# A change to a kernel

A Trainium2 kernel in raw Bass. Each change is traced through the code before it is run; then its result is given, and at the end why.

## The inputs

From the reference program:

~~~python
kernel_name = 'mk_gnn_ffn_d2_gnn_r16_1f936d'
~~~

The reference program's inputs, by name, type and shape:

~~~text
x: float32 [625, 512]
src: int32 [20000]
dst: int32 [20000]
L0_gnn_W_conv: float32 [512, 128]
L0_gnn_b_conv: float32 [128]
L0_gnn_W_lin: float32 [128, 512]
L0_gnn_b_lin: float32 [512]
L0_ffn_Wa: float32 [3, 160, 160]
L0_ffn_ba: float32 [3, 160]
L0_ffn_Ws: float32 [3, 160, 160]
L0_ffn_bs: float32 [3, 160]
L1_gnn_W: float32 [3, 512, 512]
L1_gnn_b: float32 [3, 512]
L1_ffn_Wr: float32 [15, 512]
L1_ffn_br: float32 [15]
L1_ffn_W1: float32 [16, 512, 2048]
L1_ffn_b1: float32 [16, 2048]
L1_ffn_W2: float32 [16, 2048, 512]
L1_ffn_b2: float32 [16, 512]
~~~

## The kernel

This version passes the check below. Parts that the changes do not touch are left out, as marked.

~~~python
from contextlib import ExitStack
import numpy as np
import concourse.bass as bass
from concourse import mybir
F32 = mybir.dt.float32
BF16 = mybir.dt.bfloat16
F16 = mybir.dt.float16
I32 = mybir.dt.int32
U32 = mybir.dt.uint32
ALU = mybir.AluOpType
ACT = mybir.ActivationFunctionType
AX = mybir.AxisListType
N_NODES, DIM, N_EDGES = 625, 512, 20000
NCH = 5
NC = N_NODES // NCH
KD = DIM // 128
HALF = (N_NODES + 1) // 2
NPAD = 2 * HALF
HALVES = ((0, HALF), (HALF, N_NODES))
EPS = 1e-5
RING = 4
GROUP = RING * NC
EG = N_EDGES // GROUP
LAST = NC + 2
SW = NPAD + 2
DW = NC + 1
ACT_D = 2
GE = 160
GM, GT = 128, GE - 128
CASES = 4
NT = CASES + 1
NF = 5
RESULT = 100
NE, HID = 16, 2048
MH = HID // 128
SA, SB_ = 64, 32
ROWS = SA + SB_
FIXED = 2
MORE = (N_NODES - 1) // SA
MAX_PAIRS = NE // 2 + -(-MORE // 2)
TAB = 2 * MAX_PAIRS
ROUND = 12582912.0
FREE_BANKS = ((0, 1), (2, 5), (3, 4), (6, 7))
def build(nc, x, src, dst, Wconv, bconv, Wlin, blin, Wa, ba, Ws, bs, Wg, bg, Wr, br, W1, b1, W2, b2, out):
    ctx = ExitStack()
    with ctx:
        ctx.enter_context(nc.allow_non_contiguous_dma(reason="small bias columns"))
        def sb(name, shape, dt=F32):
            return ctx.enter_context(nc.sbuf_tensor(name, shape, dt))
        def sem(name):
            return ctx.enter_context(nc.semaphore(name))
# ... lines 52 to 54 left out
        xn = sb("xn", [128, NCH, DIM])
        XT = sb("XT", [128, 4 * NPAD])
        H = sb("H", [128, NCH * DIM])
        FB = sb("FB", [128, 4 * NPAD])
        C = sb("C", [128, NCH, NPAD])
        G = sb("G", [128, KD * DIM])
        ident = sb("ident", [128, 128])
# ... lines 62 to 67 left out
        iota = sb("iota", [128, NPAD], F16)
# ... lines 69 to 88 left out
        P = ctx.enter_context(nc.psum_tensor("P", [128, 8, 512], F32))
        sqd = H[:, 1512:1512 + ACT_D * DW // 2].bitcast(BF16).rearrange("p (r n) -> p r n", r=ACT_D)
        S = H[:, 0:RING * SW // 2].bitcast(BF16).rearrange("p (r n) -> p r n", r=RING)
        D = H[:, RING * SW // 2:RING * (SW + DW) // 2].bitcast(BF16).rearrange("p (r n) -> p r n", r=RING)
# ... lines 93 to 114 left out
        def ffn_features(layer, t):
            if t < CASES:
                return (FB if layer else XT)[:, t * N_NODES:(t + 1) * N_NODES]
            return H[:, layer * N_NODES:(layer + 1) * N_NODES]
        def ffn_group(g):
            layer, h, t = g // (2 * NT), g // NT % 2, g % NT
            return (layer, t) + HALVES[h]
        bg2_b = FB[:, 0:DIM]
        fold = FB[:, DIM:DIM + 16]
        lgT = FB[:, 640:640 + N_NODES]
        wr_nat = XT[0:15, 1280:1280 + DIM]
        h_sb = H[:, 0:3 * DIM].rearrange("p (t n) -> p t n", t=3)
        xT = [H[:, 1536 + b * KD * SA:1536 + (b + 1) * KD * SA].rearrange("p (k s) -> p k s", k=KD) for b in range(2)]
        xTB = H[:, 2048:2048 + KD * SB_].rearrange("p (k s) -> p k s", k=KD)
        hT = FB[:, 0:MH * SA].rearrange("p (m s) -> p m s", m=MH)
        hTB = FB[:, MH * SA:MH * ROWS].rearrange("p (m s) -> p m s", m=MH)
        y_sb = XT[:, 1024:1280]
        y_sbB = XT[:, 1280:1280 + DIM]
        sel = XT[:, 1792:1792 + NCH * SA].rearrange("p (c s) -> p c s", c=NCH)
        selB = XT[:, 0:NCH * SB_].rearrange("p (c s) -> p c s", c=NCH)
        b1_nat = G[0:4 * NE, 0:DIM]
        b1T = G[:, 512:768]
        bT = [G[:, 768 + b * MH:768 + (b + 1) * MH] for b in range(2)]
        b2_sb = G[0:NE, 1024:1024 + DIM]
        bsel = G[0:NE, 1536:1536 + SA]
        maps = C[:, :, :].rearrange("p c n -> p (c n)")
        key_row, slot_of, slot_ofB = (maps[:, i * NPAD:i * NPAD + N_NODES] for i in range(3))
        part, part64, part32, part_t = (small[:, 756 + i:757 + i] for i in range(4))
        def sv(at, *dims):
            n = int(np.prod(dims))
            v = small[:, at:at + n]
            names = " ".join(f"d{i}" for i in range(len(dims)))
            if len(dims) > 1:
                v = v.rearrange(f"p ({names}) -> p {names}", **{f"d{i}": d for i, d in enumerate(dims)})
            return v
        leaf = sv(150, NCH, NE)
        keys = sv(716, NCH)
        oh16 = small[:, 230:230 + NCH * NE // 2].bitcast(BF16).rearrange("p (c e) -> p c e", e=NE)
        s_edges, s_x, s_wconv, s_blin, s_cols = (sem(n) for n in ("edges_in", "x_in", "wconv_in", "blin_in", "cols_in"))
# ... lines 154 to 173 left out
        s_fTz = sem("inputs_cleared")
        s_sel, s_selB = sem("tile_selector_ready"), sem("more_selector_ready")
        s_y3c, s_wint = sem("ffn_out_copied"), sem("win_tail_copied")
        s_xsum = sem("x1_plus_norm")
        s_gh, s_ghc, s_ga, s_gac, s_x3 = (sem(n) for n in ("gnn_h", "gnn_h_copied", "gnn_agg", "gnn_agg_copied", "x3_ready"))
        s_lg, s_oh, s_rank, s_table = (sem(n) for n in ("logits", "onehot16", "ranks", "table_ready"))
        s_wrz, s_fold, s_lgT, s_lgc = (sem(n) for n in ("router_cleared", "fold_ready", "logits_by_feature", "logits_copied"))
        s_b2, s_b1, s_b1T, s_b1Tc = (sem(n) for n in
            ("b2_in", "b1_in", "b1_transposed", "b1_copied"))
        s_krow, s_slot, s_bsel, s_comb, s_add = (sem(n) for n in
            ("key_rows", "slot_map_ready", "bias_selector_ready", "rows_combined", "rows_added"))
        s_xT, s_xTc = sem("tile_transposed"), sem("tile_copied")
        s_h, s_hc, s_hT, s_gelu, s_l2 = (sem(n) for n in ("hidden_bank", "hidden_copied", "hidden_transposed", "gelu_done", "expert_out"))
        s_bTc, s_ycp, s_w1u = sem("tile_bias_copied"), sem("y_copied"), sem("w1_rows_used")
        s_xTB, s_xTBc, s_hB, s_hBc, s_hTB, s_geluB, s_l2B = (sem(n) for n in ("more_transposed",
            "more_copied", "more_hidden", "more_hidden_copied", "more_hidden_transposed", "more_gelu", "more_out"))
        s_fin, s_out = sem("final_ready"), sem("out_stored")
        block = ctx.enter_context(nc.Block())
        ALL_CHUNKS = ((0, NCH),)
        LAST_CHUNKS = ((0, 3), (3, 4), (4, 5))
        def rows16(n):
            return ((0, n // 16 * 16), (n // 16 * 16, n))
        n_ffnw = [0]
        @block.sync
        def _(sp):
# ... lines 199 to 236 left out
            for b in range(2):
                for k in range(KD):
                    sp.dma_start(w1_sb[b][:, k, :], W1[b, k * 128:(k + 1) * 128, :]).then_inc(s_w1[b], 16)
                for q in range(4):
                    sp.dma_start(w2_sb[b][:, 4 * q:4 * q + 4, :],
                                 W2[b, q * DIM:(q + 1) * DIM, :].rearrange("(p m) n -> p m n", p=128)).then_inc(s_w2[b][q], 16)
            sp.wait_ge(s_blk, NCH)
            sp.dma_start(blin_b[0:NC, :], blin.rearrange("(a n) -> a n", a=1).to_broadcast([NC, DIM])).then_inc(s_blin, 16)
            sp.wait_ge(s_h0, 2)
            sp.dma_start(wlin, Wlin).then_inc(s_wlin, 16)
            sp.wait_ge(s_y3, 3)
            for l in range(3):
                if l:
                    sp.wait_ge(s_gh, NCH * l)
                sp.dma_start(Gw, Wg[l].rearrange("(k p) n -> p k n", p=128)).then_inc(s_gw, 16)
                if l == 0:
                    sp.dma_start(bg2_b[0:NC, :], bg[2:3, :].to_broadcast([NC, DIM])).then_inc(s_bg2, 16)
            sp.wait_ge(s_gh, NCH * 3)
            sp.dma_start(b1_nat, b1.rearrange("e (q n) -> (e q) n", q=4)).then_inc(s_b1, 16)
            sp.dma_start(b2_sb, b2).then_inc(s_b2, 16)
            sp.wait_ge(s_table, 1)
            last = sp.value_load(npairs_t[0:1, 0:1], min_val=NE // 2 - 1, max_val=MAX_PAIRS - 1)
            with sp.Fori(0, last) as p:
                for b in range(2):
                    done = 2 * p + b + 1
                    e = sp.value_load(tab[0:1, bass.ds(done + 1, 1)], min_val=0, max_val=NE - 1)
                    for k in range(KD):
                        if k < KD - 1:
                            sp.wait_ge(s_w1u, (done - 1) * (KD - 1) + k + 1)
                        else:
                            sp.wait_ge(s_h, done * 2)
                        sp.dma_start(w1_sb[b][:, k, :], W1[bass.ds(e, 1), k * 128:(k + 1) * 128, :].rearrange("a p n -> (a p) n")).then_inc(s_w1[b], 16)
                    for q in range(4):
                        sp.wait_ge(s_l2, 4 * (done - 1) + q + 1)
                        sp.dma_start(w2_sb[b][:, 4 * q:4 * q + 4, :],
                                     W2[bass.ds(e, 1), q * DIM:(q + 1) * DIM, :].rearrange("a (p m) n -> p (a m) n", p=128)).then_inc(s_w2[b][q], 16)
            for c in range(NCH):
                sp.wait_ge(s_fin, c + 1)
# ... lines 275 to 278 left out
        def _(pool):
            n = [0]
            def link(ins):
                n[0] += 1
                ins.then_inc(s_pool, 1)
                pool.wait_ge(s_pool, n[0])
            nc.gpsimd.iota(iota_i[:, :], pattern=[[1, NPAD]], base=0, channel_multiplier=0).then_inc(s_iota, 1)
            nc.gpsimd.iota(part_i, pattern=[[0, 1]], base=0, channel_multiplier=1)
            nc.gpsimd.iota(rev_i, pattern=[[0, NCH * 4], [-1, 16]], base=16, channel_multiplier=0).then_inc(s_rev, 1)
            nc.gpsimd.memset(wnat[:, 4, :], 0.0)
            nc.gpsimd.memset(w3_T[:, :, :], 0.0).then_inc(s_wz, 1)
# ... lines 290 to 304 left out
            pool.wait_ge(s_fTc, 1)
            nc.gpsimd.tensor_tensor(xs[0:NC, :, :], xs[0:NC, :, :], xn[0:NC, :, :], ALU.add).then_inc(s_xsum, 1)
        @block.scalar
        def _(act):
            batch_no = [0]
            def sqrt_var(batches=ALL_CHUNKS):
                for first, end in batches:
                    batch_no[0] += 1
                    act.wait_ge(s_var, batch_no[0])
                    nc.scalar.activation(rstd[0:NC, first:end], rstd[0:NC, first:end], ACT.Sqrt).then_inc(s_std, 1)
            tp_no = [0]
            def copy_chunk(c, bank):
                tp_no[0] += 1
                act.wait_ge(s_tp, tp_no[0])
                nc.scalar.activation(XTn[:, :, c * NC:(c + 1) * NC], P[:, bank, 0:KD * NC].rearrange("p (k n) -> p k n", k=KD),
                                     ACT.Copy).then_inc(s_tpc, 1)
            def copy_transposed(bank=0):
                for c in range(NCH):
                    copy_chunk(c, bank + c)
# ... lines 324 to 344 left out
            def into_c(t):
                b0, cols = 2 * (t % 3), slice(t * NC, (t + 1) * NC)
                act.wait_ge(s_turned, t + 1)
                nc.scalar.activation(C[0:NC, 0:4, cols], P[0:NC, b0, 0:4 * NC].rearrange("p (m n) -> p m n", m=4), ACT.Copy)
                nc.scalar.activation(C[0:NC, 4, cols], P[0:NC, b0 + 1, 0:NC], ACT.Copy).then_inc(s_A, 1)
            for t in range(NCH):
# ... lines 351 to 368 left out
                nc.scalar.activation(ct[t % 2][:, 0:GROUP], P[0:NC, b0, 0:GROUP], ACT.Copy, scale=dis_c[0:NC, t:t + 1])
                nc.scalar.activation(ct[t % 2][:, GROUP:N_NODES], P[0:NC, b0 + 1, 0:NC], ACT.Copy, scale=dis_c[0:NC, t:t + 1]).then_inc(s_ct, 1)
            into_c(3)
            copy_chunk(4, 6)
# ... lines 373 to 382 left out
            for g in range(1, 4 * NT, 2):
                layer, t, a, b = ffn_group(g)
                act.wait_ge(s_fm, g + 1)
                nc.scalar.activation(ffn_features(layer, t)[:, a:b], P[:, g % 8, 0:b - a], ACT.Relu,
                                     bias=(bf_c[:, t:t + 1] if layer else 0.0)).then_inc(s_fa, 1)
            act.wait_ge(s_y3, 2)
            nc.scalar.activation(y3T[:, HALF:N_NODES], P[0:2 * CASES, 5, 0:N_NODES - HALF], ACT.Identity, bias=b3_c[:, 0:1]).then_inc(s_y3c, 1)
            sqrt_var()
            copy_transposed()
# ... lines 392 to 407 left out
            last = act.value_load(npairs_t[0:1, 0:1], min_val=NE // 2 - 1, max_val=MAX_PAIRS - 1)
            def tile_out(p, b, end=False):
                i = 2 * p + b
                more = end and b == 0
# ... lines 412 to 427 left out
                if more:
                    act.wait_ge(s_l2B, 1)
                    for g in range(4):
                        nc.scalar.activation(y_sbB[g * SB_:(g + 1) * SB_, g * 128:(g + 1) * 128], P[g * SB_:(g + 1) * SB_, 5, 0:128], ACT.Copy)
                nc.scalar.activation(y_sb, P[:, 7, 0:256], ACT.Copy).then_inc(s_ycp, 1)
            with act.Fori(0, last) as p:
                for b in range(2):
# ... lines 435 to 438 left out
        def _(pe):
            def keep_warm(n, data, bank=7):
                for _ in range(n):
                    nc.tensor.matmul(P[:, bank, 0:DIM], ident[0:NC, :], data, start=True, stop=True)
# ... lines 443 to 456 left out
            def count_block(t):
# ... lines 458 to 465 left out
                with pe.Fori(0, length) as u:
                    for j in range(RING):
# ... lines 468 to 472 left out
                        nc.tensor.matmul(P[0:NC, b0 + 1, 0:LAST], hot, S[0:NC, j, GROUP:GROUP + LAST],
                                         start=False, stop=False, skip_group_check=True).then_inc(s_used, 1)
                w = GROUP - t * NC
                nc.tensor.matmul(P[0:NC, b0, 0:4 * NC], ident16, loops[0:NC, w:w + 4 * NC], start=False, stop=True, skip_group_check=True)
                nc.tensor.matmul(P[0:NC, b0 + 1, 0:LAST], ident16, loops[0:NC, w + 4 * NC:w + 4 * NC + LAST],
                                 start=False, stop=True, skip_group_check=True).then_inc(s_blk, 1)
            def turn_block(t):
                pe.wait_ge(s_ct, t + 1)
                for m in range(NCH):
                    tr = nc.tensor.transpose(P[0:NC, 2 * (t % 3) + m // 4, (m % 4) * NC:(m % 4 + 1) * NC],
                                             ct[t % 2][:, m * NC:(m + 1) * NC], ident[0:NC, 0:NC])
                tr.then_inc(s_turned, 1)
            def transpose_chunk(c, bank):
                for k in range(KD):
                    t = nc.tensor.transpose(P[:, bank, k * NC:(k + 1) * NC], xn[0:NC, c, k * 128:(k + 1) * 128], ident[0:NC, 0:NC])
                t.then_inc(s_tp, 1)
            def conv_chunk(c, bank, at):
                pe.wait_ge(s_tpc, c + 1)
                for k in range(KD):
                    mm = nc.tensor.matmul(P[0:NC, bank, at:at + 128], XTn[:, k, c * NC:(c + 1) * NC],
                                          wconv[:, k, :], start=(k == 0), stop=(k == KD - 1))
                if c >= 3:
                    mm.then_inc(s_h0, 1)
# ... lines 496 to 522 left out
            def transpose_norm(bank=0):
                ln_no[0] += 1
                for c in range(NCH):
                    pe.wait_ge(s_ln, (ln_no[0] - 1) * NCH + c + 1)
                    transpose_chunk(c, bank + c)
# ... lines 528 to 536 left out
            for c in range(NCH):
                nc.tensor.matmul(P[0:NC, c, :], agg0[:, c * NC:(c + 1) * NC], wlin, start=True, stop=True).then_inc(s_lin, 1)
            keep_warm(9, C[0:NC, 0, 0:DIM])
            pe.wait_ge(s_feat, 1)
# ... lines 541 to 585 left out
            transpose_norm()
            def gnn_h(l, first=False):
                pe.wait_ge(s_gw, 16 * (l + 1))
                for c in range(NCH):
                    if first:
                        pe.wait_ge(s_tpc, NCH + c + 1)
                    for k in range(KD):
                        if not first and c == 0 and k in (0, KD - 1):
                            pe.wait_ge(s_gac, l * (2 * KD) - (2 if k == 0 else 0))
                        mm = nc.tensor.matmul(P[0:NC, c, :], XTn[:, k, c * NC:(c + 1) * NC], Gw[:, k, :], start=(k == 0), stop=(k == KD - 1))
                    mm.then_inc(s_gh, 1)
# ... lines 597 to 614 left out
            def logits(bank, a, b):
                for k in range(KD):
                    mm = nc.tensor.matmul(P[32 * k:32 * (k + 1), bank, 0:b - a], wr_T[:, k, :], XTn[:, k, a:b], start=True, stop=True)
                mm.then_inc(s_lgT, 1)
            def logit_rows(c):
                return nc.tensor.matmul(P[0:NC, 1, c * 16:(c + 1) * 16], lgT[:, c * NC:(c + 1) * NC], fold, start=True, stop=True)
# ... lines 621 to 631 left out
            pe.wait_ge(s_tpc, 3 * NCH)
            logits(0, 4 * NC, N_NODES)
            pe.wait_ge(s_lgc, 2)
            logit_rows(4).then_inc(s_lg, 1)
            keep_warm(2, xn[0:NC, 0, :], bank=2)
            pe.wait_ge(s_oh, 1)
            nc.tensor.matmul(P[:, 6, 0:NCH * NE], tri16[0:NC, :], oh16[0:NC].rearrange("p c e -> p (c e)"),
                             start=True, stop=False, skip_group_check=True)
            for j in range(NCH):
                mm = nc.tensor.matmul(P[:, 6, (j + 1) * NE:(NCH + 1) * NE], ones16[0:NC, :],
                                      oh16[0:NC, j:j + 1, :].to_broadcast([NC, NCH - j, NE]), start=False, stop=(j == NCH - 1), skip_group_check=True)
            mm.then_inc(s_rank, 1)
            pe.wait_ge(s_b1, 16)
            for r in range(4):
                t = nc.tensor.transpose(P[:, 5, r * 4 * NE:(r + 1) * 4 * NE], b1_nat.rearrange("p (n r) -> p r n", r=4)[:, r, :], ident[0:4 * NE, 0:4 * NE])
            t.then_inc(s_b1T, 1)
            def select(i):
                pe.wait_ge(s_sel, i + 1)
                for k in range(KD):
                    for c in range(NCH):
                        mm = nc.tensor.matmul(P[:, 6, k * SA:(k + 1) * SA], xn[0:NC, c, k * 128:(k + 1) * 128], sel[0:NC, c, :],
                                              start=(c == 0), stop=(c == NCH - 1))
                mm.then_inc(s_xT, 1)
            keep_warm(4, xn[0:NC, 0, :], bank=4)
            select(0)
            for c in range(NCH):
                mm = nc.tensor.matmul(P[:, 2 + 2 * (c // 4), (c % 4) * NC:(c % 4 + 1) * NC], keys[0:NC, c:c + 1].to_broadcast([NC, 128]),
                                      ident[0:NC, 0:NC], start=True, stop=True)
            mm.then_inc(s_krow, 1)
            pe.wait_ge(s_b2, 16)
            pe.wait_ge(s_table, 1)
            last = pe.value_load(npairs_t[0:1, 0:1], min_val=NE // 2 - 1, max_val=MAX_PAIRS - 1)
            def combine(c, banks, more=False):
                for g in range(2):
                    mm = nc.tensor.matmul(P[0:NC, banks[g], 0:256], slot_of[g * SA:(g + 1) * SA, c * NC:(c + 1) * NC],
                                          y_sb[g * SA:(g + 1) * SA, :], start=True, stop=not more, skip_group_check=more)
                if more:
                    for g in range(2):
                        mm = nc.tensor.matmul(P[0:NC, banks[g], 0:256], slot_ofB[:, c * NC:(c + 1) * NC],
                                              y_sbB[:, g * 256:(g + 1) * 256], start=False, stop=True, skip_group_check=True)
                mm.then_inc(s_comb, 1)
            def tile(p, b, end=False):
                i = 2 * p + b
                more = end and b == 0
                def combine_last(c):
                    if c == 0:
                        pe.wait_ge(s_slot, i + 1)
                        pe.wait_ge(s_ycp, i + 1)
                    pe.wait_ge(s_add, 5 * i + c + 1)
                    combine(c, (2, 5), more=end and b == 1)
                pe.wait_ge(s_xTc, i + 1)
                pe.wait_ge(s_w1[b], 16 * KD * (p + 1))
                w1a = w1_sb[b][:, :, :].rearrange("p k (h g n) -> p k h g n", h=2, g=2)
                w1b = w1_sb[b][:, :, :].rearrange("p k (q n) -> p k q n", q=4)
                def first_a(h, k):
                    for g in range(2):
                        mm = nc.tensor.matmul(P[g * SA:(g + 1) * SA, h, :], xT[b][:, k, :], w1a[:, k, h, g],
                                              start=(k == 0), stop=(k == KD - 1))
                    if k == KD - 1:
                        mm.then_inc(s_h, 1)
                    elif h == 1:
                        mm.then_inc(s_w1u, 1)
                def first_b(k):
                    for g in range(4):
                        mm = nc.tensor.matmul(P[g * SB_:(g + 1) * SB_, 2, :], xTB[:, k, :], w1b[:, k, g],
                                              start=(k == 0), stop=(k == KD - 1))
                    if k == KD - 1:
                        mm.then_inc(s_hB, 1)
                def turn(to, h):
                    for j in range(4):
                        t = nc.tensor.transpose(P[:, to, j * 128:(j + 1) * 128], h_sb[:, h, j * 128:(j + 1) * 128], ident[:, :])
                    return t
                for k in range(KD):
                    first_a(0, k)
                if more:
                    pe.wait_ge(s_xTBc, 1)
                    pe.wait_ge(s_add, 5 * i + 1)
                for k in range(KD):
                    first_a(1, k)
                    if more:
                        first_b(k)
                    if k == 0:
                        pe.wait_ge(s_hc, 2 * i + 1)
                        turn(3, 0).then_inc(s_hT, 1)
                if not more:
                    combine_last(0)
                pe.wait_ge(s_hc, 2 * i + 2)
                turn(4, 1).then_inc(s_hT, 1)
                if not (end and b):
                    select(i + 1)
                if not more:
                    combine_last(1)
                def second_a(q):
                    pe.wait_ge(s_w2[b][q], 16 * (p + 1))
                    if q == 0:
                        pe.wait_ge(s_bsel, i + 1)
                        for g in range(2):
                            nc.tensor.matmul(P[g * SA:(g + 1) * SA, 7, 0:256], bsel, b2_sb[:, g * 256:(g + 1) * 256], start=True, stop=False)
                    pe.wait_ge(s_gelu, 4 * i + q + 1)
                    for m in range(4 * q, 4 * q + 4):
                        for g in range(2):
                            mm = nc.tensor.matmul(P[g * SA:(g + 1) * SA, 7, 0:256], hT[:, m, :], w2_sb[b][:, m, g * 256:(g + 1) * 256],
                                                  start=False, stop=(m == MH - 1))
                    mm.then_inc(s_l2, 1)
                def second_b(q):
                    if q == 0:
                        for g in range(4):
                            nc.tensor.matmul(P[g * SB_:(g + 1) * SB_, 5, 0:128], bsel[:, 0:SB_], b2_sb[:, g * 128:(g + 1) * 128], start=True, stop=False)
                    pe.wait_ge(s_geluB, q + 1)
                    for m in range(4 * q, 4 * q + 4):
                        for g in range(4):
                            mm = nc.tensor.matmul(P[g * SB_:(g + 1) * SB_, 5, 0:128], hTB[:, m, :], w2_sb[b][:, m, g * 128:(g + 1) * 128],
                                                  start=False, stop=(m == MH - 1))
                    return mm
                pe.wait_ge(s_ycp, i + 1)
                second_a(0)
                if more:
                    pe.wait_ge(s_hBc, 1)
                    turn(0, 2).then_inc(s_hTB, 1)
                    combine_last(0)
                for q in range(1, 4):
                    if not more:
                        combine_last(q + 1)
                    elif q == 3:
                        pe.wait_ge(s_add, 5 * i + 6)
                    second_a(q)
                    if more and q < 3:
                        combine_last(2 * q - 1)
                        combine_last(2 * q)
                if more:
                    for q in range(4):
                        mm = second_b(q)
                    mm.then_inc(s_l2B, 1)
            with pe.Fori(0, last) as p:
                for b in range(2):
                    tile(p, b)
            pe.wait_ge(s_selB, 1)
            for k in range(KD):
                for c in range(NCH):
                    t = nc.tensor.matmul(P[:, 1, k * SB_:(k + 1) * SB_], xn[0:NC, c, k * 128:(k + 1) * 128], selB[0:NC, c, :],
                                         start=(c == 0), stop=(c == NCH - 1))
            t.then_inc(s_xTB, 1)
            for b in range(2):
                tile(last, b, end=True)
            pe.wait_ge(s_slot, 2 * last + 3)
            pe.wait_ge(s_ycp, 2 * last + 3)
            pe.wait_ge(s_add, 10 * last + 11)
            for c in range(NCH):
                if c == 4:
                    pe.wait_ge(s_fin, 1)
                combine(c, FREE_BANKS[c % 4])
        @block.vector
        def _(dve):
            n = [0]
            def link(ins):
                n[0] += 1
                ins.then_inc(s_dve, 1)
                dve.wait_ge(s_dve, n[0])
# ... lines 790 to 793 left out
            nc.vector.tensor_reduce(stats[0:EG, 0, 0:1], er[:, 1, :], AX.X, ALU.min)
            nc.vector.tensor_reduce(stats[0:EG, 0, 1:2], er[:, 1, :], AX.X, ALU.max).then_inc(s_mm, 1)
            dve.wait_ge(s_iota, 1)
            link(nc.vector.tensor_copy(iota[:, :], iota_i[:, :]))
# ... lines 798 to 834 left out
            def onehots(t):
                lo_g = dve.value_load(ranges[0:1, 0, t:t + 1], min_val=0, max_val=EG - 1)
                length = dve.value_load(ranges[0:1, 1, t:t + 1], min_val=1, max_val=EG)
                base = dve.value_load(ranges[0:1, 2, t:t + 1], min_val=0, max_val=NCH * EG)
                even = t * NC - t % 2
                with dve.Fori(0, length) as u:
                    for j in range(RING):
                        dve.wait_ge(s_used, (base + u) * RING + j + 1)
                        hot = ts(S[0:NC, j, 0:NPAD], iota[0:NC, :], ef[0:NC, 0, j, bass.ds(lo_g + u, 1)], None, ALU.is_equal)
                        if j >= ACT_D:
                            hot = ts(D[0:NC, j, :], iota[0:NC, even:even + DW], ef[0:NC, 1, j, bass.ds(lo_g + u, 1)], None, ALU.is_equal)
                        hot.then_inc(s_onehot, 1)
            def invert(t):
                dve.wait_ge(s_sq, t + 1)
                nc.vector.reciprocal(dis_c[0:NC, t:t + 1], dis_c[0:NC, t:t + 1]).then_inc(s_disc, 1)
            batch_no = [0]
            def norm(chunk_ready=None, batches=ALL_CHUNKS):
                for first, end in batches:
                    for c in range(first, end):
# ... lines 854 to 859 left out
                    link(last)
                    ts(rstd[0:NC, first:end], mv[0:NC, first:end, 1], EPS, None, ALU.add).then_inc(s_var, 1)
                    batch_no[0] += 1
                    dve.wait_ge(s_std, batch_no[0])
                    link(nc.vector.reciprocal(rstd[0:NC, first:end], rstd[0:NC, first:end]))
                    for c in range(first, end):
                        ts(xn[0:NC, c, :], xs[0:NC, c, :], mv[0:NC, c, 0:1], rstd[0:NC, c:c + 1], ALU.subtract, ALU.mult).then_inc(s_ln, 1)
            onehots(0)
            dve.wait_ge(s_x, 32)
# ... lines 869 to 878 left out
            dve.wait_ge(s_h0c, 2)
            tt(h0[0:NC], h0[0:NC], dis_c[0:NC, :].unsqueeze(2).to_broadcast([NC, NCH, 128]), ALU.mult).then_inc(s_h0s, 1)
            dve.wait_ge(s_blin, 16)
            for c in range(NCH):
                last = tt(xs[0:NC, c, :], xs[0:NC, c, :], blin_b[0:NC, :], ALU.add)
            link(last)
            def x1_chunk(c):
                dve.wait_ge(s_lin, c + 1)
                tt(xs[0:NC, c, :], xs[0:NC, c, :], P[0:NC, c, :], ALU.add).then_inc(s_x1, 1)
                dve.wait_ge(s_x1, c + 1)
# ... lines 889 to 908 left out
            nc.vector.tensor_copy(fT[0:2 * NF, 0:4 * NC], P[0:2 * NF, 0, 0:4 * NC])
            nc.vector.tensor_copy(fT[0:2 * NF, 4 * NC:N_NODES], P[0:2 * NF, 1, 0:NC]).then_inc(s_fTc, 1)
            dve.wait_ge(s_ffnw, n_ffnw[0])
            for g in range(0, 4 * NT, 2):
# ... lines 913 to 918 left out
            dve.wait_ge(s_y3, 1)
            ts(y3T[:, 0:HALF], P[0:2 * CASES, 4, 0:HALF], b3_c[:, 0:1], None, ALU.add).then_inc(s_y3c, 1)
            dve.wait_ge(s_y3, 3)
            y3 = P[0:NC, 6, 0:2 * CASES * NCH].rearrange("p (c n) -> p c n", c=NCH)
# ... lines 923 to 938 left out
            with dve.Fori(0, 3) as l:
                for c in range(NCH):
                    dve.wait_ge(s_gh, l * NCH + c + 1)
                    ts(Hn[0:NC, c, :], P[0:NC, c, :], dis_c[0:NC, c:c + 1], None, ALU.mult).then_inc(s_ghc, 1)
            nc.vector.tensor_reduce(fold, ident[:, :].rearrange("p (k o) -> p o k", k=4)[:, 0:16, :], AX.X, ALU.add).then_inc(s_fold, 1)
            dve.wait_ge(s_bg2, 16)
            def x3_chunk(c):
                dve.wait_ge(s_ga, 4 * KD + c + 1)
                link(tt(xn[0:NC, c, :], P[0:NC, (5 + c) % 8, :], bg2_b[0:NC, :], ALU.add))
                stt(xs[0:NC, c, :], xn[0:NC, c, :], 0.0, xs[0:NC, c, :], ALU.max, ALU.add).then_inc(s_x3, 1)
                dve.wait_ge(s_x3, c + 1)
            norm(x3_chunk, LAST_CHUNKS)
            dve.wait_ge(s_lgT, 2)
            nc.vector.tensor_copy(lgT[:, 4 * NC:N_NODES], P[:, 0, 0:NC]).then_inc(s_lgc, 1)
            bits = sv(0, NCH, 15)
            level = [None, sv(80, NCH, 2), sv(90, NCH, 4), sv(110, NCH, 8), leaf]
            dve.wait_ge(s_lg, 1)
            dve.wait_ge(s_cols, 16 * 4)
            link(tt(bits[0:NC], P[0:NC, 1, 0:NCH * 16].rearrange("p (c n) -> p c n", n=16)[:, :, 0:15],
                    br_b[0:NC, :].unsqueeze(1).to_broadcast([NC, NCH, 15]), ALU.add))
            link(ts(bits[0:NC], bits[0:NC], 0.0, None, ALU.is_gt))
            for d in range(4):
                w = 2 ** d
                right = level[d + 1][0:NC].rearrange("p c (j t) -> p c j t", t=2)
                here = bits[0:NC, :, w - 1:2 * w - 1]
                if d == 0:
                    nc.vector.tensor_copy(right[:, :, :, 1], here)
                    link(ts(right[:, :, :, 0], here, -1.0, 1.0, ALU.mult, ALU.add))
                else:
                    link(tt(right[:, :, :, 1], level[d][0:NC], here, ALU.mult))
                    link(tt(right[:, :, :, 0], level[d][0:NC], right[:, :, :, 1], ALU.subtract))
            nc.vector.tensor_copy(oh16[0:NC], leaf[0:NC]).then_inc(s_oh, 1)
            cnt16, top, big, cap, jump, extra = (sv(230 + 16 * i, NE) for i in (3, 4, 5, 6, 7, 8))
            cmp, val, le = sv(374, NE, MORE), sv(518, NCH, NE), keys
            eid, pos, row, one, cmpq = (small[:, 374 + 28 * i:374 + 28 * (i + 1)] for i in range(5))
            cmpo = sv(518, TAB + 2 - NE, NE)
            more, last2, tmp = small[:, 744:750], small[:, 750:751], small[:, 752:756]
            ts(thr[:, :], iota[:, 0:16], float(SA), None, ALU.mult)
            dve.wait_ge(s_rank, 1)
            rank = P[0:NC, 6, 0:NCH * NE].rearrange("p (c e) -> p c e", e=NE)
            link(nc.vector.tensor_copy(cnt16[:, :], P[:, 6, NCH * NE:(NCH + 1) * NE]))
            nc.vector.memset(big[:, 0:FIXED], 0.0)
            link(stt(top[:, FIXED:NE], cnt16[:, FIXED:NE], float(NE), iota[:, FIXED:NE], ALU.mult, ALU.add))
            link(nc.vector.tensor_reduce(extra[:, 0:1], top[:, FIXED:NE], AX.X, ALU.max))
            link(ts(big[:, FIXED:NE], top[:, FIXED:NE], extra[:, 0:1], None, ALU.is_equal))
            link(ts(cap[:, :], big[:, :], float(SB_), float(SA), ALU.mult, ALU.add))
# ... lines 985 to 998 left out
            tt(sel[0:NC], iota[0:NC, 0:SA].unsqueeze(1).to_broadcast([NC, NCH, SA]),
               le[0:NC, :].unsqueeze(2).to_broadcast([NC, NCH, SA]), ALU.is_equal).then_inc(s_sel, 1)
            link(ts(more[:, 0:5], iota[:, 0:5], 2.0, cnt16[:, NE - 1:NE], ALU.mult, ALU.is_lt))
            link(nc.vector.tensor_reduce(more[:, 5:6], more[:, 0:5], AX.X, ALU.add))
# ... lines 1003 to 1021 left out
            link(stt(eidf, one, tmp[:, 2:3], eid, ALU.mult, ALU.add))
            nc.vector.tensor_copy(tab[0:1, :], eidf[0:1, :]).then_inc(s_table, 1)
            link(ts(row, pos, float(NE), float(SB_), ALU.min, ALU.mult))
            link(stt(one, pos, float(SA), row, ALU.mult, ALU.add))
            link(tt(offs[0:NC], keys[0:NC, :].unsqueeze(1).to_broadcast([NC, TAB + 2, NCH]),
                    one[0:NC, :].unsqueeze(2).to_broadcast([NC, TAB + 2, NCH]), ALU.subtract))
            def selector(to, n, i, first):
                off = small[0:NC, bass.ds(518 + i * NCH, NCH)]
                return tt(to[0:NC], iota[0:NC, first:first + n].unsqueeze(1).to_broadcast([NC, NCH, n]),
                          off.unsqueeze(2).to_broadcast([NC, NCH, n]), ALU.is_equal)
            dve.wait_ge(s_b1T, 1)
            nc.vector.tensor_copy(b1T.rearrange("p (e r) -> p r e", r=4), P[:, 5, 0:256].rearrange("p (r e) -> p r e", r=4)).then_inc(s_b1Tc, 1)
            def copy_inputs(i, b):
                dve.wait_ge(s_xT, i + 1)
                nc.vector.tensor_copy(xT[b], P[:, 6, 0:KD * SA].rearrange("p (k s) -> p k s", k=KD)).then_inc(s_xTc, 1)
            dve.wait_ge(s_table, 1)
            copy_inputs(0, 0)
            selector(sel, SA, 1, 0).then_inc(s_sel, 1)
            dve.wait_ge(s_b1Tc, 1)
            last = dve.value_load(npairs_t[0:1, 0:1], min_val=NE // 2 - 1, max_val=MAX_PAIRS - 1)
            dve.wait_ge(s_krow, 1)
            nc.vector.tensor_copy(key_row[:, 0:4 * NC], P[:, 2, 0:4 * NC])
            link(nc.vector.tensor_copy(key_row[:, 4 * NC:N_NODES], P[:, 4, 0:NC]))
            ts(slotA, one, part64, None, ALU.add)
            ts(slotB, one, part32, float(SA), ALU.add, ALU.add)
            nc.vector.memset(XT[:, 1024:1280 + DIM], 0.0)
            link(nc.vector.memset(slot_of, 0.0))
            dve.sem_inc(s_slot, 1)
            dve.sem_inc(s_add, 1)
            def tile_copies(p, b, end=False):
                i = 2 * p + b
                e = dve.value_load(tab[0:1, bass.ds(i, 1)], min_val=0, max_val=NE - 1)
                for t in range(2):
                    dve.wait_ge(s_h, 2 * i + t + 1)
                    nc.vector.tensor_copy(h_sb[:, t, :].rearrange("p (r n) -> p r n", r=4), P[:, t, :].rearrange("p (n r) -> p r n", r=4)).then_inc(s_hc, 1)
                    if t == 0:
                        nc.vector.tensor_copy(bT[b], b1T[:, bass.ds(e * MH, MH)]).then_inc(s_bTc, 1)
                        ts(bsel, part[0:NE, :].to_broadcast([NE, SA]), eidf[0:NE, bass.ds(i, 1)], None, ALU.is_equal).then_inc(s_bsel, 1)
                if end and b == 0:
                    dve.wait_ge(s_hB, 1)
                    nc.vector.tensor_copy(h_sb[:, 2, :].rearrange("p (r n) -> p r n", r=4), P[:, 2, :].rearrange("p (n r) -> p r n", r=4)).then_inc(s_hBc, 1)
                if not (end and b):
                    copy_inputs(i + 1, 1 - b)
                    if not (end and b == 0):
                        selector(sel, SA, i + 2, 0).then_inc(s_sel, 1)
                for c in range(NCH):
                    dve.wait_ge(s_comb, 5 * i + c + 1)
                    for g in range(2):
                        half = xs[0:NC, c, g * 256:(g + 1) * 256]
                        add = tt(half, half, P[0:NC, (2, 5)[g], 0:256], ALU.add)
                    add.then_inc(s_add, 1)
                if end and b == 0:
                    ts(slot_ofB, key_row, slotB[:, bass.ds(i, 1)], None, ALU.is_equal)
                ts(slot_of, key_row, slotA[:, bass.ds(i, 1)], None, ALU.is_equal).then_inc(s_slot, 1)
            with dve.Fori(0, last) as p:
                for b in range(2):
                    tile_copies(p, b)
            selector(selB, SB_, 2 * last, SA).then_inc(s_selB, 1)
            dve.wait_ge(s_xTB, 1)
            nc.vector.tensor_copy(xTB, P[:, 1, 0:KD * SB_].rearrange("p (k s) -> p k s", k=KD)).then_inc(s_xTBc, 1)
            for b in range(2):
                tile_copies(last, b, end=True)
            for c in range(NCH):
                dve.wait_ge(s_comb, 10 * last + 11 + c)
                for g in range(2):
                    half = xs[0:NC, c, g * 256:(g + 1) * 256]
                    add = tt(half, half, P[0:NC, FREE_BANKS[c % 4][g], 0:256], ALU.add)
                add.then_inc(s_fin, 1)
_INS = ["x", "src", "dst", "L0_gnn_W_conv", "L0_gnn_b_conv", "L0_gnn_W_lin", "L0_gnn_b_lin", "L0_ffn_Wa", "L0_ffn_ba",
        "L0_ffn_Ws", "L0_ffn_bs", "L1_gnn_W", "L1_gnn_b", "L1_ffn_Wr", "L1_ffn_br", "L1_ffn_W1", "L1_ffn_b1",
        "L1_ffn_W2", "L1_ffn_b2"]
def kernel(**inputs):
# ... lines 1094 to 1099 left out
    for name in _INS:
        a = _np.ascontiguousarray(inputs[name])
        arrays[f"in_{name}"] = a
        args.append(nc.dram_tensor(f"in_{name}", a.shape, _mybir.dt.from_np(a.dtype), kind="ExternalInput").ap())
    args.append(nc.dram_tensor("out_0", (N_NODES, DIM), _mybir.dt.float32, kind="ExternalOutput").ap())
# ... lines 1105 to 1108 left out
~~~

## The check

Each version is built for the chip and then run in the instruction-level simulator with its race detector on. The run must end, and the outputs must be finite and agree with the reference within bounds. A version can fail by a data race, a semaphore race, a deadlock, NaN or inf, wrong values, a read of memory that it has not written, or a refusal by the build. The simulator fills memory that was never written with NaN and refuses most reads of bytes that still belong to an earlier tile.

## Change 1, to the kernel above

~~~diff
--- before.py
+++ after.py
@@ -131,12 +131,12 @@
         y_sb = XT[:, 1024:1280]
         y_sbB = XT[:, 1280:1280 + DIM]
         sel = XT[:, 1792:1792 + NCH * SA].rearrange("p (c s) -> p c s", c=NCH)
-        selB = XT[:, 0:NCH * SB_].rearrange("p (c s) -> p c s", c=NCH)
+        selB = XT[:, 512:512 + NCH * SB_].rearrange("p (c s) -> p c s", c=NCH)
+        x_row = XT[:, 0:256]
+        x_rowB = XT[:, 256:384]
         b1_nat = G[0:4 * NE, 0:DIM]
         b1T = G[:, 512:768]
         bT = [G[:, 768 + b * MH:768 + (b + 1) * MH] for b in range(2)]
-        b2_sb = G[0:NE, 1024:1024 + DIM]
-        bsel = G[0:NE, 1536:1536 + SA]
         maps = C[:, :, :].rearrange("p c n -> p (c n)")
         key_row, slot_of, slot_ofB = (maps[:, i * NPAD:i * NPAD + N_NODES] for i in range(3))
         part, part64, part32, part_t = (small[:, 756 + i:757 + i] for i in range(4))
@@ -180,8 +180,9 @@
         s_wrz, s_fold, s_lgT, s_lgc = (sem(n) for n in ("router_cleared", "fold_ready", "logits_by_feature", "logits_copied"))
         s_b2, s_b1, s_b1T, s_b1Tc = (sem(n) for n in
             ("b2_in", "b1_in", "b1_transposed", "b1_copied"))
-        s_krow, s_slot, s_bsel, s_comb, s_add = (sem(n) for n in
-            ("key_rows", "slot_map_ready", "bias_selector_ready", "rows_combined", "rows_added"))
+        s_ids, s_idrow, s_krow, s_slot, s_yz0, s_comb, s_add = (sem(n) for n in
+            ("expert_ids", "id_rows", "key_rows", "slot_map_ready", "y_cleared", "rows_combined", "rows_added"))
+        s_xrow, s_xrowc, s_xrowB = sem("tile_rows"), sem("tile_rows_copied"), sem("more_rows")
         s_xT, s_xTc = sem("tile_transposed"), sem("tile_copied")
         s_h, s_hc, s_hT, s_gelu, s_l2 = (sem(n) for n in ("hidden_bank", "hidden_copied", "hidden_transposed", "gelu_done", "expert_out"))
         s_bTc, s_ycp, s_w1u = sem("tile_bias_copied"), sem("y_copied"), sem("w1_rows_used")
@@ -253,7 +254,9 @@
                     sp.dma_start(bg2_b[0:NC, :], bg[2:3, :].to_broadcast([NC, DIM])).then_inc(s_bg2, 16)
             sp.wait_ge(s_gh, NCH * 3)
             sp.dma_start(b1_nat, b1.rearrange("e (q n) -> (e q) n", q=4)).then_inc(s_b1, 16)
-            sp.dma_start(b2_sb, b2).then_inc(s_b2, 16)
+            sp.wait_ge(s_yz0, 1)
+            for g in range(2):
+                sp.dma_start(y_sb[g * SA:g * SA + NE, :], b2[:, g * 256:(g + 1) * 256]).then_inc(s_b2, 16)
             sp.wait_ge(s_table, 1)
             last = sp.value_load(npairs_t[0:1, 0:1], min_val=NE // 2 - 1, max_val=MAX_PAIRS - 1)
             with sp.Fori(0, last) as p:
@@ -641,24 +644,35 @@
                 mm = nc.tensor.matmul(P[:, 6, (j + 1) * NE:(NCH + 1) * NE], ones16[0:NC, :],
                                       oh16[0:NC, j:j + 1, :].to_broadcast([NC, NCH - j, NE]), start=False, stop=(j == NCH - 1), skip_group_check=True)
             mm.then_inc(s_rank, 1)
+            pe.wait_ge(s_ids, 1)
+            ids = sv(721, NCH)
+            for c in range(NCH):
+                mm = nc.tensor.matmul(P[:, 7, c * NC:(c + 1) * NC] if c < 4 else P[:, 5, 256:256 + NC],
+                                      ids[0:NC, c:c + 1].to_broadcast([NC, 128]), ident[0:NC, 0:NC], start=True, stop=True)
+            mm.then_inc(s_idrow, 1)
             pe.wait_ge(s_b1, 16)
             for r in range(4):
                 t = nc.tensor.transpose(P[:, 5, r * 4 * NE:(r + 1) * 4 * NE], b1_nat.rearrange("p (n r) -> p r n", r=4)[:, r, :], ident[0:4 * NE, 0:4 * NE])
             t.then_inc(s_b1T, 1)
             def select(i):
                 pe.wait_ge(s_sel, i + 1)
-                for k in range(KD):
-                    for c in range(NCH):
-                        mm = nc.tensor.matmul(P[:, 6, k * SA:(k + 1) * SA], xn[0:NC, c, k * 128:(k + 1) * 128], sel[0:NC, c, :],
+                for c in range(NCH):
+                    for g in range(2):
+                        mm = nc.tensor.matmul(P[g * SA:(g + 1) * SA, 6, 0:256], sel[0:NC, c, :], xn[0:NC, c, g * 256:(g + 1) * 256],
                                               start=(c == 0), stop=(c == NCH - 1))
-                mm.then_inc(s_xT, 1)
+                mm.then_inc(s_xrow, 1)
+            def turn_rows(i):
+                pe.wait_ge(s_xrowc, i + 1)
+                for j in range(2):
+                    t = nc.tensor.transpose(P[:, 6, 256 + j * 128:256 + (j + 1) * 128], x_row[:, j * 128:(j + 1) * 128], ident[:, :])
+                t.then_inc(s_xT, 1)
             keep_warm(4, xn[0:NC, 0, :], bank=4)
             select(0)
             for c in range(NCH):
                 mm = nc.tensor.matmul(P[:, 2 + 2 * (c // 4), (c % 4) * NC:(c % 4 + 1) * NC], keys[0:NC, c:c + 1].to_broadcast([NC, 128]),
                                       ident[0:NC, 0:NC], start=True, stop=True)
             mm.then_inc(s_krow, 1)
-            pe.wait_ge(s_b2, 16)
+            turn_rows(0)
             pe.wait_ge(s_table, 1)
             last = pe.value_load(npairs_t[0:1, 0:1], min_val=NE // 2 - 1, max_val=MAX_PAIRS - 1)
             def combine(c, banks, more=False):
@@ -675,6 +689,7 @@
                 more = end and b == 0
                 def combine_last(c):
                     if c == 0:
+                        pe.wait_ge(s_b2, 32)
                         pe.wait_ge(s_slot, i + 1)
                         pe.wait_ge(s_ycp, i + 1)
                     pe.wait_ge(s_add, 5 * i + c + 1)
@@ -723,28 +738,23 @@
                     combine_last(1)
                 def second_a(q):
                     pe.wait_ge(s_w2[b][q], 16 * (p + 1))
-                    if q == 0:
-                        pe.wait_ge(s_bsel, i + 1)
-                        for g in range(2):
-                            nc.tensor.matmul(P[g * SA:(g + 1) * SA, 7, 0:256], bsel, b2_sb[:, g * 256:(g + 1) * 256], start=True, stop=False)
                     pe.wait_ge(s_gelu, 4 * i + q + 1)
                     for m in range(4 * q, 4 * q + 4):
                         for g in range(2):
                             mm = nc.tensor.matmul(P[g * SA:(g + 1) * SA, 7, 0:256], hT[:, m, :], w2_sb[b][:, m, g * 256:(g + 1) * 256],
-                                                  start=False, stop=(m == MH - 1))
+                                                  start=(m == 0), stop=(m == MH - 1))
                     mm.then_inc(s_l2, 1)
                 def second_b(q):
-                    if q == 0:
-                        for g in range(4):
-                            nc.tensor.matmul(P[g * SB_:(g + 1) * SB_, 5, 0:128], bsel[:, 0:SB_], b2_sb[:, g * 128:(g + 1) * 128], start=True, stop=False)
                     pe.wait_ge(s_geluB, q + 1)
                     for m in range(4 * q, 4 * q + 4):
                         for g in range(4):
                             mm = nc.tensor.matmul(P[g * SB_:(g + 1) * SB_, 5, 0:128], hTB[:, m, :], w2_sb[b][:, m, g * 128:(g + 1) * 128],
-                                                  start=False, stop=(m == MH - 1))
+                                                  start=(m == 0), stop=(m == MH - 1))
                     return mm
                 pe.wait_ge(s_ycp, i + 1)
                 second_a(0)
+                if not (end and b):
+                    turn_rows(i + 1)
                 if more:
                     pe.wait_ge(s_hBc, 1)
                     turn(0, 2).then_inc(s_hTB, 1)
@@ -766,10 +776,13 @@
                 for b in range(2):
                     tile(p, b)
             pe.wait_ge(s_selB, 1)
-            for k in range(KD):
-                for c in range(NCH):
-                    t = nc.tensor.matmul(P[:, 1, k * SB_:(k + 1) * SB_], xn[0:NC, c, k * 128:(k + 1) * 128], selB[0:NC, c, :],
-                                         start=(c == 0), stop=(c == NCH - 1))
+            for c in range(NCH):
+                for g in range(4):
+                    mm = nc.tensor.matmul(P[g * SB_:(g + 1) * SB_, 1, 0:128], selB[0:NC, c, :], xn[0:NC, c, g * 128:(g + 1) * 128],
+                                          start=(c == 0), stop=(c == NCH - 1))
+            mm.then_inc(s_xrowB, 1)
+            pe.wait_ge(s_xrowB, 2)
+            t = nc.tensor.transpose(P[:, 1, 128:256], x_rowB, ident[:, :])
             t.then_inc(s_xTB, 1)
             for b in range(2):
                 tile(last, b, end=True)
@@ -968,6 +981,10 @@
                     link(tt(right[:, :, :, 1], level[d][0:NC], here, ALU.mult))
                     link(tt(right[:, :, :, 0], level[d][0:NC], right[:, :, :, 1], ALU.subtract))
             nc.vector.tensor_copy(oh16[0:NC], leaf[0:NC]).then_inc(s_oh, 1)
+            nc.vector.memset(XT[:, 1024:1280 + DIM], 0.0).then_inc(s_yz0, 1)
+            idv, ids = sv(518, NCH, NE), sv(721, NCH)
+            link(tt(idv[0:NC], leaf[0:NC], iota[0:NC, 0:NE].unsqueeze(1).to_broadcast([NC, NCH, NE]), ALU.mult))
+            nc.vector.tensor_reduce(ids[0:NC, :], idv[0:NC], AX.X, ALU.add).then_inc(s_ids, 1)
             cnt16, top, big, cap, jump, extra = (sv(230 + 16 * i, NE) for i in (3, 4, 5, 6, 7, 8))
             cmp, val, le = sv(374, NE, MORE), sv(518, NCH, NE), keys
             eid, pos, row, one, cmpq = (small[:, 374 + 28 * i:374 + 28 * (i + 1)] for i in range(5))
@@ -1031,10 +1048,15 @@
                           off.unsqueeze(2).to_broadcast([NC, NCH, n]), ALU.is_equal)
             dve.wait_ge(s_b1T, 1)
             nc.vector.tensor_copy(b1T.rearrange("p (e r) -> p r e", r=4), P[:, 5, 0:256].rearrange("p (r e) -> p r e", r=4)).then_inc(s_b1Tc, 1)
+            def copy_rows(i):
+                dve.wait_ge(s_xrow, i + 1)
+                nc.vector.tensor_copy(x_row, P[:, 6, 0:256]).then_inc(s_xrowc, 1)
             def copy_inputs(i, b):
                 dve.wait_ge(s_xT, i + 1)
-                nc.vector.tensor_copy(xT[b], P[:, 6, 0:KD * SA].rearrange("p (k s) -> p k s", k=KD)).then_inc(s_xTc, 1)
+                nc.vector.tensor_copy(xT[b].rearrange("p (g j) s -> p j g s", g=2),
+                                      P[:, 6, 256:512].rearrange("p (j g s) -> p j g s", j=2, g=2)).then_inc(s_xTc, 1)
             dve.wait_ge(s_table, 1)
+            copy_rows(0)
             copy_inputs(0, 0)
             selector(sel, SA, 1, 0).then_inc(s_sel, 1)
             dve.wait_ge(s_b1Tc, 1)
@@ -1044,9 +1066,9 @@
             link(nc.vector.tensor_copy(key_row[:, 4 * NC:N_NODES], P[:, 4, 0:NC]))
             ts(slotA, one, part64, None, ALU.add)
             ts(slotB, one, part32, float(SA), ALU.add, ALU.add)
-            nc.vector.memset(XT[:, 1024:1280 + DIM], 0.0)
-            link(nc.vector.memset(slot_of, 0.0))
-            dve.sem_inc(s_slot, 1)
+            dve.wait_ge(s_idrow, 1)
+            ts(slot_of[:, 0:4 * NC], P[:, 7, 0:4 * NC], part64, None, ALU.is_equal)
+            ts(slot_of[:, 4 * NC:N_NODES], P[:, 5, 256:256 + NC], part64, None, ALU.is_equal).then_inc(s_slot, 1)
             dve.sem_inc(s_add, 1)
             def tile_copies(p, b, end=False):
                 i = 2 * p + b
@@ -1056,15 +1078,16 @@
                     nc.vector.tensor_copy(h_sb[:, t, :].rearrange("p (r n) -> p r n", r=4), P[:, t, :].rearrange("p (n r) -> p r n", r=4)).then_inc(s_hc, 1)
                     if t == 0:
                         nc.vector.tensor_copy(bT[b], b1T[:, bass.ds(e * MH, MH)]).then_inc(s_bTc, 1)
-                        ts(bsel, part[0:NE, :].to_broadcast([NE, SA]), eidf[0:NE, bass.ds(i, 1)], None, ALU.is_equal).then_inc(s_bsel, 1)
                 if end and b == 0:
                     dve.wait_ge(s_hB, 1)
                     nc.vector.tensor_copy(h_sb[:, 2, :].rearrange("p (r n) -> p r n", r=4), P[:, 2, :].rearrange("p (n r) -> p r n", r=4)).then_inc(s_hBc, 1)
                 if not (end and b):
-                    copy_inputs(i + 1, 1 - b)
-                    if not (end and b == 0):
-                        selector(sel, SA, i + 2, 0).then_inc(s_sel, 1)
+                    copy_rows(i + 1)
                 for c in range(NCH):
+                    if c == 2 and not (end and b):
+                        copy_inputs(i + 1, 1 - b)
+                        if not (end and b == 0):
+                            selector(sel, SA, i + 2, 0).then_inc(s_sel, 1)
                     dve.wait_ge(s_comb, 5 * i + c + 1)
                     for g in range(2):
                         half = xs[0:NC, c, g * 256:(g + 1) * 256]
@@ -1077,8 +1100,10 @@
                 for b in range(2):
                     tile_copies(p, b)
             selector(selB, SB_, 2 * last, SA).then_inc(s_selB, 1)
+            dve.wait_ge(s_xrowB, 1)
+            nc.vector.tensor_copy(x_rowB, P[:, 1, 0:128]).then_inc(s_xrowB, 1)
             dve.wait_ge(s_xTB, 1)
-            nc.vector.tensor_copy(xTB, P[:, 1, 0:KD * SB_].rearrange("p (k s) -> p k s", k=KD)).then_inc(s_xTBc, 1)
+            nc.vector.tensor_copy(xTB, P[:, 1, 128:128 + KD * SB_].rearrange("p (k s) -> p k s", k=KD)).then_inc(s_xTBc, 1)
             for b in range(2):
                 tile_copies(last, b, end=True)
             for c in range(NCH):
~~~

### Trace

1. The hunks, in order.
   - Views: `selB` moves to XT 512:672. `x_row` (XT 0:256) and `x_rowB` (XT 256:384) are new. `b2_sb` and `bsel` go.
   - Semaphores: `s_bsel` goes. `s_ids`, `s_idrow`, `s_yz0`, `s_xrow`, `s_xrowc` and `s_xrowB` come.
   - SP: b2 is loaded in two DMAs into `y_sb` after `s_yz0`.
   - PE start: id rows go to bank 7 (0:500) and bank 5 (256:381). `select` now yields rows in bank 6 0:256, and `turn_rows` transposes them to bank 6 256:512.
   - PE tile: `s_b2` is waited in `combine_last`, bias matmuls are removed with `start=(m == 0)` instead, and `turn_rows(i + 1)` follows `second_a(0)`.
   - PE tail: `selB` rows go to bank 1 0:128, with a transpose to 128:256.
   - DVE: early memset, ids, `copy_rows`, a reordered `copy_inputs`, a first `slot_of` built from ids, and the `x_rowB` copy.

2. Does the moved memset destroy live data? It writes XT 1024:1792. `wr_nat` lies at 1280:1792. It precedes `wr_T`, which `logits` reads, and DVE has passed `dve.wait_ge(s_lg, 1)` after those PE products. `sel` starts at 1792 and is untouched. Some view definitions are left out (lines 93 to 114), so other tenants of XT cannot be listed. The printed views give no overlap with live data.

3. Is `ids` well formed? `idv` is small 518:598 and `ids` is 721:726, beside `keys` 716:721. `leaf` was completed by a link. The product is linked, then the reduction increments `s_ids`, and PE waits for 1. `val` at 518 is written later on DVE, after `s_rank` and several links, so the reduction has finished. `more` starts at 744, so no printed view meets 721:726. The definitions of `slotA`, `slotB`, `thr` and `tab` are left out.

4. Do the id rows survive? The matmul broadcasts a [125,1] column to 128 outputs against `ident[0:NC, 0:NC]`, so out[m,n] = ids[n] on all 128 partitions. Four chunks of 125 take bank 7 0:500, and chunk 4 takes bank 5 256:381. The b1 transposes then write bank 5 0:256. The Trainium skill's PSUM page says a start clears bits, not data, so columns 256:381 remain. DVE reads bank 5 for `b1T` after `s_b1T`, when PE's accesses there are complete.

5. Can PE write banks 5 or 7 while DVE builds `slot_of`? The first later write to bank 5 is combine in tile 0, behind `pe.wait_ge(s_slot, i + 1)` with i=0. The increment rides on the second `ts`, which reads bank 5 after the bank 7 read on the same in-order engine. `second_a(0)` writes bank 7 only after that PE wait. The separate `sem_inc(s_add)` may arrive early, yet `s_slot` still gates.

6. Is the bias right? `y_sb` row g*64+e holds b2[e, g*256:(g+1)*256] for e below 16, zero elsewhere. `slot_of` row g*64+s is 1 where id equals s. Tile 0's five combines therefore add b2 of each node's expert once. This replaces a combine of zeros, so counts of `s_comb` and `s_add` stay the same. All later tiles, the extra one included, drop their bias matmuls, so nothing is added twice.

7. Is the b2 DMA ordered? memset → `s_yz0` → SP → two DMAs, total 32 → `pe.wait_ge(s_b2, 32)`. No partial value is used. ACT's first overwrite of `y_sb` must follow the combines that read it. The wait is in the partly omitted `tile_out`, unchanged by the diff. SP blocks on `s_yz0` after issuing b1. DVE needs only `s_lg` and `s_cols` before it, while b1 is already issued, so the printed lines show no cycle.

8. Select and turn shapes: lhsT `sel` [125,64], rhs [125,256], output partitions g*64 onward. With c outer and g inner two groups are open in bank 6, in quadrants 0-1 and 2-3. The PSUM page says such groups are independent. Transpose j gives out[p, g*64+s] = x[s, g*256+j*128+p], which is k = 2g+j. The copy's `(g j) s -> p j g s` against `(j g s)` puts it there. All 128 rows of `x_row` are written before the full transpose.

9. Bank 6 by trips. i=0: select(0) → `s_xrow` 1 → `copy_rows(0)` → `s_xrowc` 1 → turn_rows(0) → `s_xT` 1 → `copy_inputs` → selector(1) → `s_sel` 2 → select(1). The selector follows the bank 6 read on DVE, so PE cannot return early. In tile i: select(i+1), `copy_rows` on `s_xrow` i+2, turn on `s_xrowc` i+2, `copy_inputs` on `s_xT` i+2. `x_row` is overwritten only after `s_xT` i+1 was seen. `sel` is overwritten after `s_xT`, hence after its select.

10. Does delaying `copy_inputs` to c==2 deadlock? Ordinary tile: PE issues combine 0, turn, select, combine 1, `second_a(0)`, turn_rows, combine 2. DVE copies rows, adds 0 and 1, waits for the turn, then `s_comb` 5i+3. PE's combine 2 needs `s_add` 5i+3, which is add 1's increment. A middle trip i=7 gives add 1 → 37, combine 2 waits 38 = 5*7+3; counting the initial increment, add 1 gives 1+35+2 = 38, so the first figure omitted it and the wait is met. `second_a(0)` needs gelu and weights, neither dependent on the delayed copy.

11. Tile 2*last (more): PE passes `s_add` 5i+1, issues first_b, turn, select(i+1), `second_a(0)`, turn_rows, then `s_hBc`, combine 0, q=1, combines 1 and 2. DVE copies bank 2 before `copy_rows`, so both PE waits are served. At c==2 the turn is already issued. `selector` is skipped as before. The final tile has no select, copy or turn.

12. Tail in bank 1: PE writes four 32-partition quadrants, `s_xrowB` 1. DVE waits 1, copies and increments, and PE waits 2. Could different increments meet a wait? DVE's comes only after PE's, so value 1 is PE's and 2 needs both. The transpose gives [p, g*32+s] = x[s, g*128+p], k=g, matching `xTB`. Tile `first_a(1)` returns to bank 1 after `s_xTBc`. `selB` ends at XT 672 and `x_rowB` ends at 384, apart.

13. Was a needed wait lost with the bias matmuls? `second_a(0)` still has `s_ycp` i+1 for ACT's bank 7 read. `second_b(0)` starts bank 5 after `s_add` 5i+6 at q==3. `start=(m == 0)` is taken once per group, and the groups lie in different quadrants. `s_bsel` ordered only `bsel`.

14. Forecast: no printed line leads to a fault. The riskiest access is the first `slot_of` reading banks 7 and 5, closed by `.then_inc(s_slot, 1)` with PE's `s_slot` wait. What remains is omitted tenants of XT and of small 721:726. A pass is expected.

Verdict before the run: it passes the check (chance of passing: 80 in 100).

### Result

The version passed the check. It also gave the right result on a Trainium2 chip.

## Why change 1 passed

A near version failed with a data race:

~~~text
PsumBankConflict: PSUM bank conflict (core 0): DVE READ(P) and the earlier PE WRITE(P) both use PSUM bank 0, partitions 0-31, and nothing orders them: the earlier instruction is PE instruction #1919 and engine DVE is only synchronized with PE instructions through #1912.
Prior Instruction I-2163 :  PE Matmult out=[dt.float32@P_set:[[4096, 64], [1, 512]]] in=[dt.float32@w1_0_set+6144:[[8192, 128], [1, 512]], dt.float32@H_set+1728:[[2560, 128], [1, 64]]] start_tensor_calc=False stop_tensor_calc=True tile_size=(128, 64) tile_position=(0, 0) 
[cut]
~~~

From that version to this one:

~~~diff
--- before.py
+++ after.py
@@ -783,5 +783,5 @@
             mm.then_inc(s_xrowB, 1)
             pe.wait_ge(s_xrowB, 2)
-            t = nc.tensor.transpose(P[:, 0, 0:128], x_rowB, ident[:, :])
+            t = nc.tensor.transpose(P[:, 1, 128:256], x_rowB, ident[:, :])
             t.then_inc(s_xTB, 1)
             for b in range(2):
@@ -1104,5 +1104,5 @@
             nc.vector.tensor_copy(x_rowB, P[:, 1, 0:128]).then_inc(s_xrowB, 1)
             dve.wait_ge(s_xTB, 1)
-            nc.vector.tensor_copy(xTB, P[:, 0, 0:KD * SB_].rearrange("p (k s) -> p k s", k=KD)).then_inc(s_xTBc, 1)
+            nc.vector.tensor_copy(xTB, P[:, 1, 128:128 + KD * SB_].rearrange("p (k s) -> p k s", k=KD)).then_inc(s_xTBc, 1)
             for b in range(2):
                 tile_copies(last, b, end=True)
~~~

The place that the near version broke is the transpose of the extra tile's rows, just before `tile(last, b, end=True)`. PE transposes `x_rowB` and DVE copies the result to `xTB`, while PE goes straight into the last pair.

In the passing version both use `P[:, 1, 128:256]`. PE's next write to bank 1 is `first_a(1, k)`, which stands behind `pe.wait_ge(s_xTBc, 1)`. That semaphore is incremented by the DVE copy itself.

The near version put the transpose and the copy in bank 0. There `first_a(0, k)` is issued before that wait, so nothing holds it until DVE has read. The message's write fits `first_a(0, 3)`, g=0: `w1_0_set+6144` is 3*2048, `H_set+1728` is 1536+3*64, and start is false with stop true. Seven matmuls after #1912 is #1919, so #1912 is likely the transpose behind `s_xTB`. The message does not name the DVE read, but the `xTB` copy is the only DVE read that the repair moves out of bank 0.

The deciding rule is in the message and the PSUM page of the Trainium skill: two engines on one bank and quadrant must be ordered, even at different columns. Before the change the `selB` result also sat in bank 1, behind the same wait.

The trace in hindsight. The forecast was right. Step 12 decided it: "Tile `first_a(1)` returns to bank 1 after `s_xTBc`". It did not note that bank 0 would lack this protection.

Step 7 is false in "DVE needs only `s_lg` and `s_cols` before it": DVE also waits earlier on `s_bg2`, `s_ga`, and `dve.wait_ge(s_lgT, 2)`. None depends on the new SP wait, so its conclusion stands. Step 10's "add 1 → 37" is false: 1+35+2 = 38, as the same step then says.

Steps 2, 3 and 7 rest partly on left-out lines (XT and `small` tenants, `tile_out`). The pass and the chip run give no sign of a fault there.

To carry over. When a transposed intermediate moves to another PSUM bank, find PE's next write to that bank and check that a wait on the reader's copy stands before it, not merely before a later write to a different bank.
